# Latent cross-attention block followed by a gated FFN with ternary weights

A Trainium2 kernel in raw Bass, and a series of changes to it. Each change is traced through the code, then its result is given.

The kernel runs eight head pairs of four attention units each: PE writes scores into `ps_s`, DVE takes the maximum, ACT the exponential, Pool scales by the inverse row sum, and PE accumulates the context in `ps_ctx`, with projections as side tasks in `ps_side`. Beside this, SP stages FFN weights in the two halves of `w_stage`; pairs 0 to 3 sum their absolute values on ACT, and pairs 4 to 7 turn them into ternary values in `wq8`. After that, `ffn_steps` pipelines eight token tiles over steps -1 to 9, with PE, ACT, DVE and Pool each running their own `step` on double buffers chosen by `k`. Each engine has its own instruction stream, and counting semaphores such as `w_taken`, `h_done`, `q3T_ready` and `out_done` order the streams. Most waits ask for a count computed from the pair or step index.

## The inputs

The reference program's inputs, by name, type and shape:

~~~text
x: float32 [2, 512, 512]
ctx_512: float32 [2, 1024, 128]
g_xattn: float32 [1]
g_ffn: float32 [1]
L0_xattn_Wq: float32 [2048, 512]
L0_xattn_w_kc_q: float32 [16, 128, 384]
L0_xattn_w_kc_kv: float32 [16, 128, 128]
L0_xattn_W_qr: float32 [16, 384, 64]
L0_xattn_W_kr: float32 [16, 128, 64]
L0_xattn_Wo: float32 [512, 2048]
L0_ffn_w1: float32 [2048, 512]
L0_ffn_g1: float32 [512]
L0_ffn_w2: float32 [2048, 512]
L0_ffn_g2: float32 [512]
L0_ffn_w3: float32 [512, 2048]
L0_ffn_g3: float32 [2048]
~~~

## The kernel

This version passes the check below. Parts that the changes do not touch are left out, as marked.

~~~python
from contextlib import ExitStack
import numpy as np
import concourse.bass as bass
from concourse import mybir
ALU = mybir.AluOpType
ACT = mybir.ActivationFunctionType
F32 = mybir.dt.float32
F32R = mybir.dt.float32r
BF16 = mybir.dt.bfloat16
FP8 = mybir.dt.float8e4
I32 = mybir.dt.int32
AX_X = mybir.AxisListType.X
P = 128
BATCH, SEQ, DIM = 2, 512, 512
LCTX, DC = 1024, 128
HEADS, HK, DCQ, R = 16, 128, 384, 64
FF = 2048
TOK = BATCH * SEQ
TT = TOK // P
ST = SEQ // P
LT = LCTX // P
DT = DIM // P
QT = DCQ // P
PAIRS = HEADS // 2
UNITS = 2 * HEADS
NF = 512
WPARTS = 4
WHALF = FF // 2
LN_EPS = 1e-05
RMS_EPS = 1e-08
QMAX = 127.0
MAGIC = 1.5 * 2.0 ** 23
ATANH_HALF = 0.5493061443340549
SCORE_STEP = {0: 0, 2: 1, 3: 2, 5: 3}
WEIGHT_STEPS = {0: (2,), 1: (3,), 3: (1, 3, 4, 6)}
STEP_ORDER = (1, 4, 6, 7, 2, 5, 3, 0)
def side_tasks(w, first, last):
    if w == 0:
        tasks = [("q", 1), ("k", 2, 0), ("k", 2, 1)] + [("out", 1, s) for s in range(ST)] * (not first)
    elif w == 1:
        tasks = [("m",), ("k", 3, 0), ("a",), ("k", 3, 1), ("b", 0), ("b", 1)]
        tasks = [t for t in tasks if not (last and t[0] in "ma")]
    elif w == 2:
        tasks = [("q", 0), ("k", 0, 0), ("k", 0, 1)] * (not last) + [("out", 0, s) for s in range(ST)]
    else:
        tasks = [("k", 1, 0), ("k", 1, 1)] * (not last)
    return dict(zip(sorted(STEP_ORDER[:len(tasks)]), tasks))
PROLOGUE_TASKS = [("m",), ("a",), ("k", 0, 0), ("k", 0, 1), ("q", 0), ("k", 1, 0), ("k", 1, 1)]
def orders(first, last):
    seq = [t for w in range(4) for _, t in sorted(side_tasks(w, first, last).items())]
    skip = ST if first else 0
    return {t: i + skip for i, t in enumerate(seq)}
ORDER = {"first": orders(True, False), "mid": orders(False, False), "last": orders(False, True)}
SIDE_PER_PAIR = len(ORDER["mid"])
SIDE_BASE = len(PROLOGUE_TASKS) - ST
HI_KINDS = ("q", "k", "b")
HI_ORDER = {v: {t: i for i, t in enumerate([t for t in o if t[0] in HI_KINDS])} for v, o in ORDER.items()}
HI_PER_PAIR = len(HI_ORDER["mid"])
HI_BASE = sum(t[0] in HI_KINDS for t in PROLOGUE_TASKS)
def side_index(p, variant, task):
    return SIDE_PER_PAIR * p + (SIDE_BASE + ORDER[variant][task])
def hi_index(p, variant, task):
    return HI_PER_PAIR * p + (HI_BASE + HI_ORDER[variant][task])
LN_VAR_DONE = 3
ROPE_DONE = 5
def build(nc, A):
    with ExitStack() as ctx:
        def sb(name, shape, dt=F32):
            return ctx.enter_context(nc.sbuf_tensor(name, shape, dt))
        def pst(name, shape, dt=F32):
            return ctx.enter_context(nc.psum_tensor(name, shape, dt))
        def sem(name):
            return ctx.enter_context(nc.semaphore(name))
        ident = sb("ident", [P, P])
        x_sb = sb("x_sb", [P, TT, DIM])
        small = sb("small", [P, 256])
        wq8 = sb("wq8", [P, 3 * WPARTS, FF], FP8)
        E = sb("E", [P, 2, ST, LCTX])
        w_sum = small[:, 0:24]
# ... lines 80 to 94 left out
        def sa(name, shape, dt=F32):
            return att.enter_context(nc.sbuf_tensor(name, shape, dt))
# ... lines 97 to 109 left out
        mz = sa("mz", [P, 2, P])
        b_hi = sa("b_hi", [P, 2, DIM], F32R)
        b_lo = sa("b_lo", [P, 2, DIM], F32R)
        wk_hi = sa("wk_hi", [P, 2, 2, R], F32R)
        wk_lo = sa("wk_lo", [P, 2, 2, R], F32R)
        wq_s = sa("wq_s", [P, 2, DIM])
        wkcq_s = sa("wkcq_s", [P, 2, QT, HK])
        wqr_s = sa("wqr_s", [P, 2, QT, R])
        wkv_s = sa("wkv_s", [P, 2, DC])
        wkr_s = sa("wkr_s", [P, 2, R])
        wo_s = sa("wo_s", [P, 2, DIM])
        w_stage = sa("w_stage", [P, 2, WHALF])
        w_neg = sa("w_neg", [P, WHALF], BF16)
        w_tern = sa("w_tern", [P, WHALF], FP8)
        att.close()
        qn12 = sb("qn12", [P, 2, 2, DIM], BF16)
        q12T = sb("q12T", [P, 2, 2, DT, P], BF16)
        y_f = sb("y_f", [P, 2, DIM])
        yg = sb("yg", [P, 2, 2, DIM])
        junk = sb("junk", [P, FF + DIM])
        sil = sb("sil", [P, 2, NF])
        h_f = sb("h_f", [P, 2, FF])
        hg = sb("hg", [P, 2, FF])
        qn3 = sb("qn3", [P, 2, FF], BF16)
        q3T = sb("q3T", [P, 2, FF // P, P], BF16)
        identb = sb("identb", [P, P], BF16)
        fs = sb("fs", [P, 128])
        f_atanh = fs[:, 0:3]
        f_scr = fs[:, 3:21]
        f_w127 = fs[:, 21:24]
        y_ms = fs[:, 24:26]
        y_rms = fs[:, 26:28]
        y_am = fs[:, 28:32]
        y_fac = fs[:, 32:36]
        y_deq = fs[:, 36:40]
        h_ms = fs[:, 40:42]
        h_rms = fs[:, 42:44]
        h_am4 = fs[:, 44:52]
# ... lines 148 to 155 left out
        g_bc = E[:, 0, :, :].rearrange("p a b -> p (a b)")
        g12 = g_bc[:, 0:2 * DIM].rearrange("p (k d) -> p k d", k=2)
        g3 = g_bc[:, 2 * DIM:2 * DIM + FF]
        ps_s = pst("ps_s", [P, 2, LCTX])
        ps_et = pst("ps_et", [P, 2, NF])
        ps_ctx = pst("ps_ctx", [P, NF])
        ps_side = pst("ps_side", [P, NF])
        ps_s4 = ps_s[:, :, :].rearrange("p a (b c) -> p (a b) c", c=NF)
        xn = E[:, 1, :, :].rearrange("p a b -> p (a b)").rearrange("p (t d) -> p t d", d=DIM)
        E0 = E[:, 0, :, :].rearrange("p a b -> p (a b)")
        kv_raw = E0[:, 0:BATCH * LCTX].rearrange("p (b l d) -> p b l d", b=BATCH, d=DC)
        rot = E0[:, BATCH * LCTX:].rearrange("p (b l d) -> p b l d", b=BATCH, d=DC)
        trig = w_stage[:, :, :].rearrange("p c (l d) -> p c l d", d=DC)
        ld_x, ld_ctx, ld_const, ld_gate = (sem(n) for n in ("ld_x", "ld_ctx", "ld_const", "ld_gate"))
        ld_qw, ld_kr, ld_bw, ld_g = (sem(n) for n in ("ld_qw", "ld_kr", "ld_bw", "ld_g"))
        ld_w = [sem("ld_w0"), sem("ld_w1")]
        dve_pro, pow_done, xn_ready, xnt_psum, xnt_copied = (
            sem(n) for n in ("dve_pro", "pow_done", "xn_ready", "xnt_psum", "xnt_copied"))
        kv_ready, kvhi_ready, kvt_psum, kvthi_ready, kvt_ready = (
            sem(n) for n in ("kv_ready", "kvhi_ready", "kvt_psum", "kvthi_ready", "kvt_ready"))
        gate_ready, mz_zeroed = sem("gate_ready"), sem("mz_zeroed")
        side_done, side_hi, side_freed = sem("side_done"), sem("side_hi"), sem("side_freed")
        wkhi_ready, wk_ready = sem("wkhi_ready"), sem("wk_ready")
        scores_done, max_done, exp_done, inv_done, scaled = (
            sem(n) for n in ("scores_done", "max_done", "exp_done", "inv_done", "scaled"))
        et_done, ethi_done, et_split, pv_done, ctxhi_done, ctx_done = (
            sem(n) for n in ("et_done", "ethi_done", "et_split", "pv_done", "ctxhi_done", "ctx_done"))
        pool_passed, pe_passed = sem("pool_passed"), sem("pe_passed")
        w_taken, w_total, thr_chain, w_neg_ready, w_tern_ready = (
            sem(n) for n in ("w_taken", "w_total", "thr_chain", "w_neg_ready", "w_tern_ready"))
        x_dram = A["x"].rearrange("(t p) d -> p t d", p=P)
        out_dram = A["out"].rearrange("(t p) d -> p t d", p=P)
        ctx_dram = A["ctx"].rearrange("(b l p) d -> p b l d", p=P, b=BATCH)
        trig_dram = A["trig"].rearrange("c (l p) d -> p c l d", p=P)
        block = ctx.enter_context(nc.Block())
        LAST_SIDE = SIDE_PER_PAIR * 7 + SIDE_BASE + len(ORDER["last"])
        def is0(p):
            return isinstance(p, int) and p == 0
        def next_unit(p, w):
            return (p, w + 1) if w < 3 else (p + 1, 0)
        def keys_index(p, variant, w):
            nw = (w + 1) % 4
            if nw == 1:
                if is0(p):
                    return len(PROLOGUE_TASKS) - 1
                return SIDE_PER_PAIR * p + (SIDE_BASE - SIDE_PER_PAIR + ORDER["mid"][("k", 1, 1)])
            return side_index(p, variant, ("k", nw, 1))
        y_ready, yg_ready, yam_ready, yms_ready, yms_scaled, yrms_ready, yfac_chain, q12_ready = (
            sem(n) for n in ("y_ready", "yg_ready", "yam_ready", "yms_ready", "yms_scaled", "yrms_ready",
                             "yfac_chain", "q12_ready"))
        t12_done, q12T_ready, gate_done, up_done, sil_done, h_done, hg_done, ham_ready = (
            sem(n) for n in ("t12_done", "q12T_ready", "gate_done", "up_done", "sil_done", "h_done", "hg_done",
                             "ham_ready"))
        hms_ready, hms_scaled, hrms_ready, hfac_chain, hround_done, q3_ready, t3_done, q3T_ready = (
            sem(n) for n in ("hms_ready", "hms_scaled", "hrms_ready", "hfac_chain", "hround_done", "q3_ready",
                             "t3_done", "q3T_ready"))
        mm3_done, out_done, stored, ffn_chain, atanh_dve, atanh_act, ln2_var, ln2_done = (
            sem(n) for n in ("mm3_done", "out_done", "stored", "ffn_chain", "atanh_dve", "atanh_act", "ln2_var",
                             "ln2_done"))
        HC = FF // NF
        YCH, HCH = 4, 4
        def ffn_steps(step, loop):
            step(-1, 1, prep=True)
            step(0, 0, mm=True, prep=True)
            step(1, 1, mm=True, prep=True, quant=True)
            with loop(1, 3) as j:
                for k in range(2):
                    step(2 * j + k, k, mm=True, prep=True, quant=True, out=True)
            step(6, 0, mm=True, prep=True, quant=True, out=True)
            step(7, 1, mm=True, quant=True, out=True)
            step(8, 0, quant=True, out=True)
            step(9, 1, out=True)
        def x_tile(t):
            return x_sb[:, bass.ds(t, 1), :].rearrange("p o d -> p (o d)")
        def ffn_sp(sp):
            sp.wait_ge(et_done, LT * (UNITS - 1))
            sp.dma_start(g12[:, 0, :], A["g1"].partition_broadcast(P)).then_inc(ld_g, 16)
            sp.dma_start(g12[:, 1, :], A["g2"].partition_broadcast(P)).then_inc(ld_g, 16)
            sp.dma_start(g3, A["g3"].partition_broadcast(P)).then_inc(ld_g, 16)
            with sp.Fori(0, TT) as t:
                sp.wait_ge(out_done, t + 1)
                sp.dma_start(out_dram[:, bass.ds(t, 1), :], x_sb[:, bass.ds(t, 1), :]).then_inc(stored, 16)
            sp.wait_ge(stored, 16 * TT)
        def ffn_pool(pool):
            pool.wait_ge(ln2_var, 1)
            nc.gpsimd.tensor_tensor(ln2_rstd, ln2_eps, minus_half, ALU.pow).then_inc(ln2_done, 1)
            def inv_root(ms, scaled_sem, ready_sem, n, out, t):
                pool.sem_inc(pool_passed, 1)
                nc.gpsimd.tensor_scalar(ms, ms, 1.0 / n, RMS_EPS, ALU.mult, ALU.add).then_inc(scaled_sem, 1)
                pool.wait_ge(scaled_sem, t + 1)
                nc.gpsimd.tensor_tensor(out, ms, minus_half[:, 0:1], ALU.pow).then_inc(ready_sem, 1)
            def step(t, k, mm=False, prep=False, quant=False, out=False):
                for c in range(HC if mm else 1):
                    if mm:
                        cols = slice(c * NF, (c + 1) * NF)
                        if c == 0:
                            pool.wait_ge(ld_g, 48)
                            if not (isinstance(t, int) and t < 2):
                                pool.wait_ge(q3_ready, t - 1)
                        pool.wait_ge(h_done, 4 * t + (c + 1))
                        nc.gpsimd.tensor_tensor(hg[:, k, cols], h_f[:, k, cols], g3[:, cols], ALU.mult).then_inc(hg_done, 1)
                    if prep and c == 0:
                        pool.wait_ge(yms_ready, t + 2)
                        inv_root(y_ms[:, 1 - k:2 - k], yms_scaled, yrms_ready, DIM, y_rms[:, 1 - k:2 - k], t + 1)
                if mm:
                    pool.wait_ge(hms_ready, t + 1)
                    inv_root(h_ms[:, k:k + 1], hms_scaled, hrms_ready, FF, h_rms[:, k:k + 1], t)
            ffn_steps(step, pool.Fori)
        def ffn_pe(pe):
            pe.wait_ge(w_taken, 48)
            t12 = ps_ctx[:, :].bitcast(BF16).rearrange("p (i c s) -> p i c s", i=2, c=DT)
            t3 = ps_et[:, :, :].rearrange("p a b -> p (a b)").bitcast(BF16).rearrange("p (a c s) -> p a c s", a=2, c=8)
            def step(t, k, mm=False, prep=False, quant=False, out=False):
                for c in range(HC if mm else 0):
                    cols = slice(c * NF, (c + 1) * NF)
                    pe.wait_ge(q12T_ready, t + 1)
                    if not (isinstance(t, int) and t == 0 and c < 2):
                        pe.wait_ge(h_done, 4 * t + (c - 1))
                    pe.sem_inc(pe_passed, 1)
                    for i, done in ((0, gate_done), (1, up_done)):
                        for d in range(DT):
                            last = nc.tensor.matmul(ps_s4[:, 2 * i + c % 2, :], q12T[:, k, i, d, :],
                                                    wq8[:, DT * i + d, cols], start=(d == 0), stop=(d == DT - 1))
                        last.then_inc(done, 1)
                if prep:
                    pe.wait_ge(q12_ready, t + 2)
                    if not (isinstance(t, int) and t < 0):
                        pe.wait_ge(q12T_ready, t + 1)
                    for i in range(2):
                        for d in range(DT):
                            last = nc.tensor.transpose(t12[:, i, d, :], qn12[:, 1 - k, i, d * P:(d + 1) * P], identb[:, :])
                    last.then_inc(t12_done, 1)
                if out:
                    pe.wait_ge(q3_ready, t - 1)
                    pe.wait_ge(q3T_ready, 2 * t - 4)
                    for a in range(2):
                        for c in range(8):
                            last = nc.tensor.transpose(t3[:, a, c, :], qn3[:, k, (8 * a + c) * P:(8 * a + c + 1) * P], identb[:, :])
                        last.then_inc(t3_done, 1)
                    pe.wait_ge(q3T_ready, 2 * t - 2)
                    pe.wait_ge(out_done, t - 2)
                    pe.sem_inc(pe_passed, 1)
                    for f in range(FF // P):
                        last = nc.tensor.matmul(ps_side[:, :], q3T[:, k, f, :], wq8[:, 2 * DT + f // 4, (f % 4) * NF:(f % 4 + 1) * NF],
                                                start=(f == 0), stop=(f == FF // P - 1))
                    last.then_inc(mm3_done, 1)
            ffn_steps(step, pe.Fori)
        def ffn_act(act):
            act.wait_ge(atanh_dve, 4)
            nc.scalar.activation(f_scr[:, 3:6], f_scr[:, 0:3], ACT.Ln).then_inc(atanh_act, 1)
            act.wait_ge(atanh_dve, 5)
            nc.scalar.activation(f_scr[:, 6:9], f_atanh, ACT.Tanh).then_inc(atanh_act, 1)
            t12 = ps_ctx[:, :].bitcast(BF16)
            t3 = ps_et[:, :, :].rearrange("p a b -> p (a b)").bitcast(BF16).rearrange("p (a c) -> p a c", a=2)
            def step(t, k, mm=False, prep=False, quant=False, out=False):
                def silu(c):
                    act.wait_ge(gate_done, 4 * t + (c + 1))
                    nc.scalar.activation(sil[:, c % 2, :], ps_s4[:, c % 2, :], ACT.Silu,
                                         scale=y_deq[:, 2 * k:2 * k + 1]).then_inc(sil_done, 1)
                if mm:
                    silu(0)
                if prep:
                    if not (isinstance(t, int) and t < 0):
                        act.wait_ge(yms_ready, t + 1)
                    act.wait_ge(y_ready, t + 2)
                    nc.scalar.activation(junk[:, FF:], y_f[:, 1 - k, :], ACT.Square,
                                         accum_out=y_ms[:, 1 - k:2 - k]).then_inc(yms_ready, 1)
                if mm:
                    silu(1)
                    silu(2)
                if quant:
                    act.wait_ge(hfac_chain, HCH * t)
                    nc.scalar.activation(hg[:, 1 - k, :], hg[:, 1 - k, :], ACT.Identity, bias=magic,
                                         scale=h_fac[:, 1 - k:2 - k]).then_inc(hround_done, 1)
                if mm:
                    silu(3)
                if prep:
                    act.wait_ge(t12_done, t + 2)
                    copy_act(q12T[:, 1 - k, :, :, :].rearrange("p i c s -> p (i c s)"), t12).then_inc(q12T_ready, 1)
                if out:
                    for a in range(2):
                        act.wait_ge(t3_done, 2 * t + (a - 3))
                        copy_act(q3T[:, k, 8 * a:8 * a + 8, :].rearrange("p c s -> p (c s)"), t3[:, a, :]).then_inc(q3T_ready, 1)
                if mm:
                    if not (isinstance(t, int) and t < 1):
                        act.wait_ge(hms_ready, t)
                    act.wait_ge(h_done, 4 * t + 4)
                    nc.scalar.activation(junk[:, 0:FF], h_f[:, k, :], ACT.Square, accum_out=h_ms[:, k:k + 1]).then_inc(hms_ready, 1)
            ffn_steps(step, act.Fori)
        def ffn_dve(dve):
            count = [0]
            def link(ins):
                count[0] += 1
                ins.then_inc(ffn_chain, 1)
                dve.wait_ge(ffn_chain, count[0])
            one_m, arg = f_scr[:, 9:12], f_scr[:, 0:3]
            nc.vector.tensor_copy(identb[:, :], ident[:, :])
            nc.vector.memset(magic, MAGIC)
            nc.vector.tensor_scalar(one_m, w_mean, -1.0, 1.0, ALU.mult, ALU.add).then_inc(atanh_dve, 1)
            dve.wait_ge(atanh_dve, 1)
# ... lines 356 to 376 left out
            link(nc.vector.tensor_scalar(f_w127, f_atanh, g_tanh[:, 1:2], None, ALU.mult))
            dve.wait_ge(ln2_done, 1)
            dve.wait_ge(ld_g, 48)
            def step(t, k, mm=False, prep=False, quant=False, out=False):
                n = 1 - k
                def product(c):
                    cols = slice(c * NF, (c + 1) * NF)
                    if c == 0 and not (isinstance(t, int) and t < 2):
                        dve.wait_ge(hms_ready, t - 1)
                        dve.wait_ge(hg_done, 4 * t - 4)
                    dve.wait_ge(up_done, 4 * t + (c + 1))
                    dve.wait_ge(sil_done, 4 * t + (c + 1))
                    nc.vector.scalar_tensor_tensor(h_f[:, k, cols], ps_s4[:, 2 + c % 2, :], y_deq[:, 2 * k + 1:2 * k + 2],
                                                   sil[:, c % 2, :], ALU.mult, ALU.mult).then_inc(h_done, 1)
                def chunk_max(c):
                    dve.wait_ge(hg_done, 4 * t + (c + 1))
                    nc.vector.tensor_reduce(h_am4[:, 4 * k + c:4 * k + c + 1], hg[:, k, c * NF:(c + 1) * NF], AX_X,
                                            ALU.max, apply_absolute_value=True).then_inc(ham_ready, 1)
                def prep_norm():
                    if not (isinstance(t, int) and t < 1):
                        dve.wait_ge(yms_ready, t)
                    nc.vector.tensor_scalar(y_f[:, n, :], x_tile(t + 1), fs[:, bass.ds(2 * t + 66, 1)],
                                            fs[:, bass.ds(t + 81, 1)], ALU.subtract, ALU.mult).then_inc(y_ready, 1)
                    dve.wait_ge(y_ready, t + 2)
                    nc.vector.tensor_tensor(yg[:, n, 0, :], y_f[:, n, :], g12[:, 0, :], ALU.mult)
                    nc.vector.tensor_tensor(yg[:, n, 1, :], y_f[:, n, :], g12[:, 1, :], ALU.mult).then_inc(yg_ready, 1)
                    dve.wait_ge(yg_ready, t + 2)
                    nc.vector.tensor_reduce(y_am[:, 2 * n:2 * n + 2], yg[:, n, :, :], AX_X, ALU.max,
                                            apply_absolute_value=True).then_inc(yam_ready, 1)
                def scales(am, rms, fac, deq, weight, chain, at):
                    def chained(i, ins):
                        ins.then_inc(chain, 1)
                        dve.wait_ge(chain, at + (i + 1))
                    chained(0, nc.vector.tensor_scalar(am, am, rms, 1e-4, ALU.mult, ALU.max))
                    chained(1, nc.vector.reciprocal(fac, am))
                    nc.vector.tensor_tensor(deq, am, weight, ALU.mult)
                    chained(2, nc.vector.tensor_scalar(fac, fac, rms, QMAX, ALU.mult, ALU.mult))
# ... lines 414 to 434 left out
                if quant:
                    dve.wait_ge(hrms_ready, t)
                    dve.wait_ge(ham_ready, 4 * t)
                    if not (isinstance(t, int) and t < 3):
                        dve.wait_ge(out_done, t - 2)
                    nc.vector.tensor_reduce(h_am[:, n:n + 1], h_am4[:, 4 * n:4 * n + 4], AX_X, ALU.max).then_inc(hfac_chain, 1)
                    dve.wait_ge(hfac_chain, HCH * t - (HCH - 1))
                    scales(h_am[:, n:n + 1], h_rms[:, n:n + 1], h_fac[:, n:n + 1], h_deq[:, n:n + 1], f_w127[:, 2:3],
                           hfac_chain, HCH * t - (HCH - 1))
                if mm:
                    product(2)
                    chunk_max(1)
                if prep:
                    prep_quant()
                if mm:
                    product(3)
                    chunk_max(2)
                if quant:
                    dve.wait_ge(hround_done, t)
                    if not (isinstance(t, int) and t < 3):
                        dve.wait_ge(t3_done, 2 * t - 4)
                    nc.vector.tensor_scalar(qn3[:, n, :], hg[:, n, :], MAGIC, QMAX, ALU.subtract, ALU.min).then_inc(q3_ready, 1)
                if mm:
                    chunk_max(3)
                if out:
                    dve.wait_ge(mm3_done, t - 1)
                    x = x_tile(t - 2)
                    nc.vector.scalar_tensor_tensor(x, ps_side[:, :], h_deq[:, k:k + 1], x, ALU.mult, ALU.add).then_inc(out_done, 1)
            ffn_steps(step, dve.Fori)
        def load_qw(sp, p):
            sp.dma_start(wq_s[:, :, :], A["wq"][bass.ds(p, 1)].rearrange("o h k d -> k (o h) d")).then_inc(ld_qw, 16)
            sp.dma_start(wkcq_s[:, :, :, :], A["wkcqT"][bass.ds(p, 1)].rearrange("o q h t k -> q (o h) t k")).then_inc(ld_qw, 16)
            sp.dma_start(wqr_s[:, :, :, :], A["wqr"][bass.ds(p, 1)].rearrange("o q h t r -> q (o h) t r")).then_inc(ld_qw, 16)
        def load_kr(sp, p):
            sp.dma_start(wkr_s[:, :, :], A["wkr"][bass.ds(p, 1)].rearrange("o h d r -> d (o h) r")).then_inc(ld_kr, 16)
        def sp_pair(sp, p, variant, part):
            if variant != "last":
                sp.wait_ge(side_done, 2 if is0(p) else SIDE_PER_PAIR * p + (SIDE_BASE - SIDE_PER_PAIR + ORDER["mid"][("a",)] + 1))
                load_qw(sp, p + 1)
                sp.wait_ge(wk_ready, 2 * p + 2)
                load_kr(sp, p + 1)
            if not is0(p):
                sp.wait_ge(side_done, SIDE_PER_PAIR * p + (SIDE_BASE - SIDE_PER_PAIR + ORDER["mid"][("b", 1)] + 1))
            sp.dma_start(wkv_s[:, :, :], A["wkv"][bass.ds(p, 1)].rearrange("o h k d -> k (o h) d")).then_inc(ld_bw, 16)
            sp.dma_start(wo_s[:, :, :], A["woT"][bass.ds(p, 1)].rearrange("o h k d -> k (o h) d")).then_inc(ld_bw, 16)
            for g in range(6):
                if not (is0(p) and g < 2):
                    sp.wait_ge(w_taken, 6 * p + (g - 1))
                j, half = divmod(g, 2)
                sp.dma_start(w_stage[:, half, :], A["wffn"][bass.ds(part + WPARTS * j, 1), :, half * WHALF:(half + 1) * WHALF]
# ... lines 485 to 491 left out
            load_kr(sp, 0)
            sp.wait_ge(dve_pro, ROPE_DONE)
            sp_pair(sp, 0, "first", 0)
            with sp.Fori(1, 4) as p:
                sp_pair(sp, p, "mid", p)
            with sp.Fori(4, 7) as p:
                sp_pair(sp, p, "mid", p - 4)
            sp_pair(sp, 7, "last", 3)
            ffn_sp(sp)
        def pool_unit(pool, p, w):
            for t in range(ST):
                e = E[:, w % 2, t, :]
                k = (w % 2) * ST + t
                pool.wait_ge(inv_done, 16 * p + (4 * w + t + 1))
                pool.sem_inc(pool_passed, 1)
                nc.gpsimd.tensor_scalar(e, e, rowinv[:, k:k + 1], 1.0, ALU.mult, ALU.mult).then_inc(scaled, 1)
        def pool_pair(pool, p, last=False):
            for w in range(4 - last):
                pool_unit(pool, *next_unit(p, w))
        @block.gpsimd
        def _(pool):
            pool.dma_start(g_raw[:, 0:1], A["g_x"].partition_broadcast(P)).then_inc(ld_gate, 16)
            pool.dma_start(g_raw[:, 1:2], A["g_f"].partition_broadcast(P)).then_inc(ld_gate, 16)
            pool.wait_ge(dve_pro, LN_VAR_DONE)
            nc.gpsimd.tensor_tensor(ln_rstd, ln_eps, minus_half, ALU.pow).then_inc(pow_done, 1)
            pool_unit(pool, 0, 0)
            pool_pair(pool, 0)
            with pool.Fori(1, 4) as p:
                pool_pair(pool, p)
            pool.wait_ge(w_taken, 24)
            nc.gpsimd.partition_all_reduce(w_tot, w_sum, P, bass.bass_isa.ReduceOp.add).then_inc(w_total, 1)
            with pool.Fori(4, 7) as p:
                pool_pair(pool, p)
            pool_pair(pool, 7, last=True)
            ffn_pool(pool)
        def side_matmuls(pe, p, variant, task, at=None):
            idx = side_index(p, variant, task) if at is None else at
            if not is0(idx):
                pe.wait_ge(side_freed, idx)
            kind = task[0]
            q = p if at is not None else p + 1
            if kind == "m":
                pe.wait_ge(ld_qw, 48 * q + 48)
                if at is not None:
                    pe.wait_ge(mz_zeroed, 1)
                for h in range(2):
# ... lines 538 to 547 left out
            elif kind == "k":
                _, w, j = task
                b, h = divmod(w, 2)
                if at is not None:
                    pe.wait_ge(wk_ready, h + 1)
                    pe.wait_ge(kvt_ready, 4)
# ... lines 554 to 557 left out
                wl = wk_lo[:, h, :, :].rearrange("p a r -> p (a r)")
                nc.tensor.matmul(ps_side[:, :], wh, kvT_hi[:, b, cols], start=True, stop=False)
                nc.tensor.matmul(ps_side[:, :], wl, kvT_hi[:, b, cols], start=False, stop=False)
                last = nc.tensor.matmul(ps_side[:, :], wh, kvT_lo[:, b, cols], start=False, stop=True)
            elif kind == "q":
                b = task[1]
                if at is not None:
                    pe.wait_ge(xnt_copied, TT)
                for c in range(DT):
# ... lines 567 to 581 left out
        def score_matmuls(pe, p, w, t):
            if not (is0(p) and w == 0 and t < 2):
                pe.wait_ge(exp_done, 16 * p + (4 * w + t - 1))
            b, h = divmod(w, 2)
            lhsT = q_st[:, b, h, t * P:(t + 1) * P]
            for j in range(2):
                cols = slice(j * NF, (j + 1) * NF)
                nc.tensor.matmul(ps_s[:, t % 2, cols], lhsT, k_hi[:, w % 2, cols], start=True, stop=False)
                last = nc.tensor.matmul(ps_s[:, t % 2, cols], lhsT, k_lo[:, w % 2, cols], start=False, stop=True)
            last.then_inc(scores_done, 1)
        def pv_matmuls(pe, p, w, c):
            pe.wait_ge(et_split, 32 * p + (8 * w + c + 1))
            if c == 0 and not (is0(p) and w == 0):
                pe.wait_ge(ctx_done, 4 * p + w)
            b = w // 2
            nc.tensor.matmul(ps_ctx[:, :], kv_hi[:, b, c, :], et_hi[:, c % 2, :], start=(c == 0), stop=False)
            nc.tensor.matmul(ps_ctx[:, :], kv_lo[:, b, c, :], et_hi[:, c % 2, :], start=False, stop=False)
            nc.tensor.matmul(ps_ctx[:, :], kv_hi[:, b, c, :], et_lo[:, c % 2, :], start=False, stop=(c == LT - 1))\
                .then_inc(pv_done, 1)
# ... lines 601 to 624 left out
        def pe_last_out(pe, s):
            pe.wait_ge(side_freed, LAST_SIDE + s)
            pe.wait_ge(ctx_done, UNITS)
            cols = slice(s * P, (s + 1) * P)
            for h in range(2):
                nc.tensor.matmul(ps_side[:, :], ctx_hi[:, 1, h, cols], b_hi[:, h, :], start=(h == 0), stop=False)
                nc.tensor.matmul(ps_side[:, :], ctx_lo[:, 1, h, cols], b_hi[:, h, :], start=False, stop=False)
                last = nc.tensor.matmul(ps_side[:, :], ctx_hi[:, 1, h, cols], b_lo[:, h, :], start=False, stop=(h == 1))
            last.then_inc(side_done, 1)
# ... lines 634 to 668 left out
        def copy_act(out, in_):
            return nc.scalar.activation(out, in_, ACT.Copy)
# ... lines 671 to 684 left out
        def wk_high(act, h, ready):
            act.wait_ge(ld_kr, ready)
            copy_act(wk_hi[:, h, :, :], wkr_s[:, h, :].rearrange("p (o r) -> p o r", o=1).broadcast_to([P, 2, R]))\
                .then_inc(wkhi_ready, 1)
        def exp_tile(act, p, w, t):
            act.wait_ge(max_done, 16 * p + (4 * w + t + 1))
            k = (w % 2) * ST + t
            nc.scalar.activation(E[:, w % 2, t, :], ps_s[:, t % 2, :], ACT.Exp, bias=negmax[:, k:k + 1],
                                 accum_out=rowsum[:, k:k + 1]).then_inc(exp_done, 1)
        def ctx_high(act, p, w):
            act.wait_ge(pv_done, 32 * p + (8 * w + 8))
            copy_act(ctx_hi[:, w // 2, w % 2, :], ps_ctx[:, :]).then_inc(ctxhi_done, 1)
        def sum_half(act, p, g, part):
            j, half = divmod(g, 2)
            if not (is0(p) and g == 0):
                act.wait_ge(w_taken, 6 * p + g)
            act.wait_ge(ld_w[half], 48 * p + 16 * (j + 1))
            at = part * 2 + (8 * j + half)
            nc.scalar.activation(w_neg[:, :], w_stage[:, half, :], ACT.Abs, accum_out=w_sum[:, bass.ds(at, 1)])\
                .then_inc(w_taken, 1)
        def act_pair(act, p, variant, mode, part):
            g = 0
            for w in range(4):
                tasks = side_tasks(w, variant == "first", variant == "last")
                for c in range(LT):
                    if c == 1 and w:
                        ctx_high(act, p, w - 1)
                    elif c == 1 and variant != "first":
# ... lines 713 to 715 left out
                    if c in tasks and tasks[c][0] in HI_KINDS:
                        side_high(act, p, variant, tasks[c])
                    if c in SCORE_STEP and not (variant == "last" and w == 3):
                        exp_tile(act, *next_unit(p, w), SCORE_STEP[c])
                    if c == 5 and w in (1, 2) and variant != "last":
# ... lines 721 to 725 left out
        def _(act):
# ... lines 727 to 752 left out
            with act.Fori(4, 7) as p:
                act_pair(act, p, "mid", "quant", p - 4)
            act_pair(act, 7, "last", "quant", 3)
            ctx_high(act, 7, 3)
            ffn_act(act)
        def lo_part(out, full, hi):
            return nc.vector.tensor_tensor(out, full, hi.bitcast(F32), ALU.subtract)
# ... lines 760 to 784 left out
        def wk_low(dve, h, ready):
            dve.wait_ge(wkhi_ready, ready)
            nc.vector.tensor_tensor(wk_lo[:, h, :, :], wkr_s[:, h, :].rearrange("p (o r) -> p o r", o=1).broadcast_to([P, 2, R]),
                                    wk_hi[:, h, :, :].bitcast(F32), ALU.subtract).then_inc(wk_ready, 1)
        def max_tile(dve, p, w, t):
            dve.wait_ge(scores_done, 16 * p + (4 * w + t + 1))
            k = (w % 2) * ST + t
            nc.vector.tensor_reduce(negmax[:, k:k + 1], ps_s[:, t % 2, :], AX_X, ALU.max, negate=True).then_inc(max_done, 1)
        def inv_tile(dve, p, w, t):
            dve.wait_ge(exp_done, 16 * p + (4 * w + t + 1))
            k = (w % 2) * ST + t
            nc.vector.reciprocal(rowinv[:, k:k + 1], rowsum[:, k:k + 1]).then_inc(inv_done, 1)
        def ctx_low(dve, p, w):
            dve.wait_ge(ctxhi_done, 4 * p + (w + 1))
            lo_part(ctx_lo[:, w // 2, w % 2, :], ps_ctx[:, :], ctx_hi[:, w // 2, w % 2, :]).then_inc(ctx_done, 1)
        wq8_words = wq8[:, :, :].rearrange("p a b -> p (a b)").bitcast(I32)
        def quant_start(dve, p, g):
            j, half = divmod(g, 2)
            dve.wait_ge(w_taken, 6 * p + g)
            dve.wait_ge(ld_w[half], 48 * p + 16 * (j + 1))
            nc.vector.tensor_scalar(w_neg[:, :], w_stage[:, half, :], w_nthr[:, j:j + 1], None, ALU.is_lt)\
                .then_inc(w_neg_ready, 1)
        def quant_end(dve, p, g, part):
            j, half = divmod(g, 2)
            nc.vector.scalar_tensor_tensor(w_tern[:, :], w_stage[:, half, :], w_thr[:, j:j + 1], w_neg[:, :],
                                           ALU.is_gt, ALU.subtract, saturate=False).then_inc(w_tern_ready, 1)
            dve.wait_ge(w_tern_ready, 6 * p + (g - 24 + 1))
            at = part * (FF // 4) + (j * WPARTS * FF // 4 + half * WHALF // 4)
            nc.vector.tensor_copy(wq8_words[:, bass.ds(at, WHALF // 4)], w_tern[:, :].bitcast(I32)).then_inc(w_taken, 1)
        INV_STEP = {s + 1: t for s, t in SCORE_STEP.items()}
        def dve_pair(dve, p, variant, mode, part):
# ... lines 816 to 842 left out
        def _(dve):
            count = [0]
            def link(ins):
                count[0] += 1
                ins.then_inc(dve_pro, 1)
                dve.wait_ge(dve_pro, count[0])
# ... lines 849 to 869 left out
            nc.vector.tensor_tensor(kv_raw, kv_raw, rot, ALU.add).then_inc(kv_ready, 1)
            dve.wait_ge(pow_done, 1)
            for t in range(TT):
                nc.vector.tensor_scalar(xn[:, t, :], x_sb[:, t, :], ln_mv[:, t, 0:1], ln_rstd[:, t:t + 1],
# ... lines 874 to 899 left out
            dve.wait_ge(thr_chain, 1)
            nc.vector.tensor_scalar(w_mean, w_mean, 1.0 / (DIM * FF), None, ALU.mult).then_inc(thr_chain, 1)
            dve.wait_ge(thr_chain, 2)
            nc.vector.tensor_scalar(w_thr, w_mean, RMS_EPS, ATANH_HALF, ALU.add, ALU.mult)
# ... lines 904 to 914 left out
def trig_tables():
    inv_freq = (np.float32(1.0) / np.float32(10000.0) ** (np.arange(0, DC, 2, dtype=np.float32) / np.float32(DC))).astype(np.float32)
    freqs = np.arange(LCTX, dtype=np.float32)[:, None] * inv_freq[None, :]
    cos = np.repeat(np.cos(freqs), 2, axis=-1)
    sin = np.repeat(np.sin(freqs), 2, axis=-1)
    sin[:, :DC // 2] *= -1
    return np.stack([cos, sin]).astype(np.float32)
def kernel(**inputs):
# ... lines 923 to 944 left out
    aps = {k[3:]: nc.dram_tensor(k, v.shape, mybir.dt.from_np(v.dtype), kind="ExternalInput").ap() for k, v in arrays.items()}
    aps["out"] = nc.dram_tensor("out", (TOK, DIM), F32, kind="ExternalOutput").ap()
# ... lines 947 to 950 left out
~~~

## The check

Each version is built for the chip and then run in the instruction-level simulator with its race detector on. The run must end, and the outputs must be finite and agree with the reference within bounds. A version can fail by a data race (a PSUM bank conflict among them), a semaphore race, a deadlock, NaN or inf, wrong values, a read of memory that it has not written, or a refusal by the build. The simulator fills memory that was never written with NaN and refuses most reads of bytes that still belong to an earlier tile.

## Change 1, to the kernel above

~~~diff
--- before.py
+++ after.py
@@ -126,7 +126,7 @@
         q12T = sb("q12T", [P, 2, 2, DT, P], BF16)
         y_f = sb("y_f", [P, 2, DIM])
         yg = sb("yg", [P, 2, 2, DIM])
-        junk = sb("junk", [P, FF + DIM])
+        junk = sb("junk", [P, FF])
         sil = sb("sil", [P, 2, NF])
         h_f = sb("h_f", [P, 2, FF])
         hg = sb("hg", [P, 2, FF])
@@ -180,7 +180,6 @@
             sem(n) for n in ("scores_done", "max_done", "exp_done", "inv_done", "scaled"))
         et_done, ethi_done, et_split, pv_done, ctxhi_done, ctx_done = (
             sem(n) for n in ("et_done", "ethi_done", "et_split", "pv_done", "ctxhi_done", "ctx_done"))
-        pool_passed, pe_passed = sem("pool_passed"), sem("pe_passed")
         w_taken, w_total, thr_chain, w_neg_ready, w_tern_ready = (
             sem(n) for n in ("w_taken", "w_total", "thr_chain", "w_neg_ready", "w_tern_ready"))
         x_dram = A["x"].rearrange("(t p) d -> p t d", p=P)
@@ -240,7 +239,7 @@
             pool.wait_ge(ln2_var, 1)
             nc.gpsimd.tensor_tensor(ln2_rstd, ln2_eps, minus_half, ALU.pow).then_inc(ln2_done, 1)
             def inv_root(ms, scaled_sem, ready_sem, n, out, t):
-                pool.sem_inc(pool_passed, 1)
+                pool.wait_ge(ln2_done, 1)
                 nc.gpsimd.tensor_scalar(ms, ms, 1.0 / n, RMS_EPS, ALU.mult, ALU.add).then_inc(scaled_sem, 1)
                 pool.wait_ge(scaled_sem, t + 1)
                 nc.gpsimd.tensor_tensor(out, ms, minus_half[:, 0:1], ALU.pow).then_inc(ready_sem, 1)
@@ -262,7 +261,6 @@
                     inv_root(h_ms[:, k:k + 1], hms_scaled, hrms_ready, FF, h_rms[:, k:k + 1], t)
             ffn_steps(step, pool.Fori)
         def ffn_pe(pe):
-            pe.wait_ge(w_taken, 48)
             t12 = ps_ctx[:, :].bitcast(BF16).rearrange("p (i c s) -> p i c s", i=2, c=DT)
             t3 = ps_et[:, :, :].rearrange("p a b -> p (a b)").bitcast(BF16).rearrange("p (a c s) -> p a c s", a=2, c=8)
             def step(t, k, mm=False, prep=False, quant=False, out=False):
@@ -271,7 +269,7 @@
                     pe.wait_ge(q12T_ready, t + 1)
                     if not (isinstance(t, int) and t == 0 and c < 2):
                         pe.wait_ge(h_done, 4 * t + (c - 1))
-                    pe.sem_inc(pe_passed, 1)
+                    pe.wait_ge(w_taken, 48)
                     for i, done in ((0, gate_done), (1, up_done)):
                         for d in range(DT):
                             last = nc.tensor.matmul(ps_s4[:, 2 * i + c % 2, :], q12T[:, k, i, d, :],
@@ -294,7 +292,7 @@
                         last.then_inc(t3_done, 1)
                     pe.wait_ge(q3T_ready, 2 * t - 2)
                     pe.wait_ge(out_done, t - 2)
-                    pe.sem_inc(pe_passed, 1)
+                    pe.wait_ge(w_taken, 48)
                     for f in range(FF // P):
                         last = nc.tensor.matmul(ps_side[:, :], q3T[:, k, f, :], wq8[:, 2 * DT + f // 4, (f % 4) * NF:(f % 4 + 1) * NF],
                                                 start=(f == 0), stop=(f == FF // P - 1))
@@ -315,10 +313,8 @@
                 if mm:
                     silu(0)
                 if prep:
-                    if not (isinstance(t, int) and t < 0):
-                        act.wait_ge(yms_ready, t + 1)
                     act.wait_ge(y_ready, t + 2)
-                    nc.scalar.activation(junk[:, FF:], y_f[:, 1 - k, :], ACT.Square,
+                    nc.scalar.activation(junk[:, 0:DIM], y_f[:, 1 - k, :], ACT.Square,
                                          accum_out=y_ms[:, 1 - k:2 - k]).then_inc(yms_ready, 1)
                 if mm:
                     silu(1)
@@ -337,10 +333,8 @@
                         act.wait_ge(t3_done, 2 * t + (a - 3))
                         copy_act(q3T[:, k, 8 * a:8 * a + 8, :].rearrange("p c s -> p (c s)"), t3[:, a, :]).then_inc(q3T_ready, 1)
                 if mm:
-                    if not (isinstance(t, int) and t < 1):
-                        act.wait_ge(hms_ready, t)
                     act.wait_ge(h_done, 4 * t + 4)
-                    nc.scalar.activation(junk[:, 0:FF], h_f[:, k, :], ACT.Square, accum_out=h_ms[:, k:k + 1]).then_inc(hms_ready, 1)
+                    nc.scalar.activation(junk[:, :], h_f[:, k, :], ACT.Square, accum_out=h_ms[:, k:k + 1]).then_inc(hms_ready, 1)
             ffn_steps(step, act.Fori)
         def ffn_dve(dve):
             count = [0]
@@ -501,9 +495,9 @@
         def pool_unit(pool, p, w):
             for t in range(ST):
                 e = E[:, w % 2, t, :]
+                pool.wait_ge(inv_done, 16 * p + (4 * w + t + 1))
                 k = (w % 2) * ST + t
-                pool.wait_ge(inv_done, 16 * p + (4 * w + t + 1))
-                pool.sem_inc(pool_passed, 1)
+                pool.wait_ge(pow_done, 1)
                 nc.gpsimd.tensor_scalar(e, e, rowinv[:, k:k + 1], 1.0, ALU.mult, ALU.mult).then_inc(scaled, 1)
         def pool_pair(pool, p, last=False):
             for w in range(4 - last):
@@ -696,8 +690,6 @@
             copy_act(ctx_hi[:, w // 2, w % 2, :], ps_ctx[:, :]).then_inc(ctxhi_done, 1)
         def sum_half(act, p, g, part):
             j, half = divmod(g, 2)
-            if not (is0(p) and g == 0):
-                act.wait_ge(w_taken, 6 * p + g)
             act.wait_ge(ld_w[half], 48 * p + 16 * (j + 1))
             at = part * 2 + (8 * j + half)
             nc.scalar.activation(w_neg[:, :], w_stage[:, half, :], ACT.Abs, accum_out=w_sum[:, bass.ds(at, 1)])\
~~~

The change gives both ACT Square outputs overlapping `junk` ranges, drops ACT waits before writes of `junk` and `w_neg`, and puts constant waits where `pool_passed` and `pe_passed` were incremented. Two things are to be checked: whether successive ACT writes of `junk` and `w_neg` are ordered, and whether the waits on `w_taken`, `ln2_done` and `pow_done` are met and leave every earlier wait in force.

Inside an FFN step the `h_f` Square waits `act.wait_ge(h_done, 4 * t + 4)`. The last of those increments is `product(3)`, which waits for `silu(3)`, and `silu(3)` stands behind the `y_f` Square on ScalarE's strict FIFO queue. That `junk` write is covered.

`w_neg` is written earlier, in `sum_half`. `WEIGHT_STEPS` has six entries, one for each g, and puts g = 3 and g = 4 at adjacent steps of unit 3. At p = 0, g = 4 the only wait left in `sum_half` is `ld_w[0]` at 48, for load 4. SP issues load 4 once `w_taken` reaches 6p + (g - 1) = 3, which counts sums 0, 1 and 2. Sum 3 also fills `w_neg`, and its completion is the fourth increment. The Trainium skill, page "ScalarE: Activation LUTs", says back-to-back ACTIVATEs overlap, so issue order does not separate sums 3 and 4.

The constant waits come after the existing ones and are met: earlier Pool instructions give `pow_done` and `ln2_done`, and `w_taken` totals 6 x 8 = 48. The unordered `w_neg` writes are a data race, though no printed line reads the Abs values, so a chip would lose nothing.

Verdict: it fails with a data race.

Result: the version failed with a data race.

~~~text
RaceCondition: Single-core race (core 0)
WRITE(w_neg) without proper synchronization with prior op WRITE(w_neg) which is Activation instruction #93, but this WRITE is only synchronized with Activation instructions through #91.
Prior Instruction I-4036 : ACT Activation wait:S[ld_w1]>=32 out=[dt.bfloat16@w_neg_set:[[1024, 128], [1, 1024]], dt.float32@small_set+9:[[256, 128], [1, 1]]] in=[dt.float32@w_stage_set+1024:[[2048, 128], [1, 1024]], 0, 1, 0] func=ActivationFunctionType.Abs  update:S[w_taken]++1
Current Instruction I-4042 : ACT Activation wait:S[ld_w0]>=48 out=[dt.bfloat16@w_neg_set:[[1024, 128], [1, 1024]], dt.float32@small_set+16:[[256, 128], [1, 1]]] in=[dt.float32@w_stage_set:[[2048, 128], [1, 1024]], 0, 1, 0] func=ActivationFunctionType.Abs  update:S[w_taken]++1
~~~

## Change 2, to the kernel above

~~~diff
--- before.py
+++ after.py
@@ -126,7 +126,7 @@
         q12T = sb("q12T", [P, 2, 2, DT, P], BF16)
         y_f = sb("y_f", [P, 2, DIM])
         yg = sb("yg", [P, 2, 2, DIM])
-        junk = sb("junk", [P, FF + DIM])
+        junk = sb("junk", [P, FF])
         sil = sb("sil", [P, 2, NF])
         h_f = sb("h_f", [P, 2, FF])
         hg = sb("hg", [P, 2, FF])
@@ -180,7 +180,6 @@
             sem(n) for n in ("scores_done", "max_done", "exp_done", "inv_done", "scaled"))
         et_done, ethi_done, et_split, pv_done, ctxhi_done, ctx_done = (
             sem(n) for n in ("et_done", "ethi_done", "et_split", "pv_done", "ctxhi_done", "ctx_done"))
-        pool_passed, pe_passed = sem("pool_passed"), sem("pe_passed")
         w_taken, w_total, thr_chain, w_neg_ready, w_tern_ready = (
             sem(n) for n in ("w_taken", "w_total", "thr_chain", "w_neg_ready", "w_tern_ready"))
         x_dram = A["x"].rearrange("(t p) d -> p t d", p=P)
@@ -240,7 +239,6 @@
             pool.wait_ge(ln2_var, 1)
             nc.gpsimd.tensor_tensor(ln2_rstd, ln2_eps, minus_half, ALU.pow).then_inc(ln2_done, 1)
             def inv_root(ms, scaled_sem, ready_sem, n, out, t):
-                pool.sem_inc(pool_passed, 1)
                 nc.gpsimd.tensor_scalar(ms, ms, 1.0 / n, RMS_EPS, ALU.mult, ALU.add).then_inc(scaled_sem, 1)
                 pool.wait_ge(scaled_sem, t + 1)
                 nc.gpsimd.tensor_tensor(out, ms, minus_half[:, 0:1], ALU.pow).then_inc(ready_sem, 1)
@@ -271,7 +269,6 @@
                     pe.wait_ge(q12T_ready, t + 1)
                     if not (isinstance(t, int) and t == 0 and c < 2):
                         pe.wait_ge(h_done, 4 * t + (c - 1))
-                    pe.sem_inc(pe_passed, 1)
                     for i, done in ((0, gate_done), (1, up_done)):
                         for d in range(DT):
                             last = nc.tensor.matmul(ps_s4[:, 2 * i + c % 2, :], q12T[:, k, i, d, :],
@@ -287,14 +284,15 @@
                     last.then_inc(t12_done, 1)
                 if out:
                     pe.wait_ge(q3_ready, t - 1)
-                    pe.wait_ge(q3T_ready, 2 * t - 4)
                     for a in range(2):
+                        if not (isinstance(t, int) and t == 2):
+                            pe.wait_ge(q3T_ready, 2 * t + (a - 5))
                         for c in range(8):
                             last = nc.tensor.transpose(t3[:, a, c, :], qn3[:, k, (8 * a + c) * P:(8 * a + c + 1) * P], identb[:, :])
                         last.then_inc(t3_done, 1)
                     pe.wait_ge(q3T_ready, 2 * t - 2)
-                    pe.wait_ge(out_done, t - 2)
-                    pe.sem_inc(pe_passed, 1)
+                    if not (isinstance(t, int) and t == 2):
+                        pe.wait_ge(out_done, t - 2)
                     for f in range(FF // P):
                         last = nc.tensor.matmul(ps_side[:, :], q3T[:, k, f, :], wq8[:, 2 * DT + f // 4, (f % 4) * NF:(f % 4 + 1) * NF],
                                                 start=(f == 0), stop=(f == FF // P - 1))
@@ -315,10 +313,8 @@
                 if mm:
                     silu(0)
                 if prep:
-                    if not (isinstance(t, int) and t < 0):
-                        act.wait_ge(yms_ready, t + 1)
                     act.wait_ge(y_ready, t + 2)
-                    nc.scalar.activation(junk[:, FF:], y_f[:, 1 - k, :], ACT.Square,
+                    nc.scalar.activation(junk[:, 0:DIM], y_f[:, 1 - k, :], ACT.Square,
                                          accum_out=y_ms[:, 1 - k:2 - k]).then_inc(yms_ready, 1)
                 if mm:
                     silu(1)
@@ -337,10 +333,8 @@
                         act.wait_ge(t3_done, 2 * t + (a - 3))
                         copy_act(q3T[:, k, 8 * a:8 * a + 8, :].rearrange("p c s -> p (c s)"), t3[:, a, :]).then_inc(q3T_ready, 1)
                 if mm:
-                    if not (isinstance(t, int) and t < 1):
-                        act.wait_ge(hms_ready, t)
                     act.wait_ge(h_done, 4 * t + 4)
-                    nc.scalar.activation(junk[:, 0:FF], h_f[:, k, :], ACT.Square, accum_out=h_ms[:, k:k + 1]).then_inc(hms_ready, 1)
+                    nc.scalar.activation(junk[:, :], h_f[:, k, :], ACT.Square, accum_out=h_ms[:, k:k + 1]).then_inc(hms_ready, 1)
             ffn_steps(step, act.Fori)
         def ffn_dve(dve):
             count = [0]
@@ -501,9 +495,8 @@
         def pool_unit(pool, p, w):
             for t in range(ST):
                 e = E[:, w % 2, t, :]
+                pool.wait_ge(inv_done, 16 * p + (4 * w + t + 1))
                 k = (w % 2) * ST + t
-                pool.wait_ge(inv_done, 16 * p + (4 * w + t + 1))
-                pool.sem_inc(pool_passed, 1)
                 nc.gpsimd.tensor_scalar(e, e, rowinv[:, k:k + 1], 1.0, ALU.mult, ALU.mult).then_inc(scaled, 1)
         def pool_pair(pool, p, last=False):
             for w in range(4 - last):
@@ -696,8 +689,6 @@
             copy_act(ctx_hi[:, w // 2, w % 2, :], ps_ctx[:, :]).then_inc(ctxhi_done, 1)
         def sum_half(act, p, g, part):
             j, half = divmod(g, 2)
-            if not (is0(p) and g == 0):
-                act.wait_ge(w_taken, 6 * p + g)
             act.wait_ge(ld_w[half], 48 * p + 16 * (j + 1))
             at = part * 2 + (8 * j + half)
             nc.scalar.activation(w_neg[:, :], w_stage[:, half, :], ACT.Abs, accum_out=w_sum[:, bass.ds(at, 1)])\
~~~

The change removes `pool_passed` and `pe_passed`, shares one smaller `junk`, drops ACT waits before `junk` and `w_neg` writes, and waits on `q3T_ready` per half of `t3`. Two things are to be checked: whether each value the loop gives the `q3T_ready` wait can be met and covers the half being overwritten, and whether successive ACT writes of `junk` and `w_neg` are ordered.

ACT copies both halves of `t3` once per out step, so after step t - 1 `q3T_ready` stands at 2t - 4, with half 0 as copy 2t - 5 and half 1 as copy 2t - 4. The new wait asks 2t + (a - 5), exactly the copy of the half being overwritten. At t = 2 in the loop it asks -1 and 0, and no earlier copy exists; the printed lines do not say whether a wait for -1 is met, but it stands in `ffn_pe`, after the attention part in which `sum_half` runs. The halves are covered.

For `w_neg`, `sum_half` keeps only its `ld_w[half]` wait. Beyond the first two loads of pair 0, load g is issued after `w_taken` reaches 6p + (g - 1). `WEIGHT_STEPS` puts g = 3 and g = 4 at adjacent steps of unit 3. With p = 0 and g = 4 the count is 3: sums 0, 1 and 2. Sum 3 writes the same 1024 columns and signals only with increment 4, which no wait printed ahead of load 4 or sum 4 names.

By the Trainium skill's page "ScalarE: Activation LUTs", back-to-back ACTIVATEs overlap, so nothing shown finishes sum 3 before sum 4 writes. The `junk` writes run later, in `ffn_act`, so this race is met first. A chip would lose nothing, since no printed line reads the Abs values.

Verdict: it fails with a data race.

Result: the version failed with a data race.

~~~text
RaceCondition: Single-core race (core 0)
WRITE(w_neg) without proper synchronization with prior op WRITE(w_neg) which is Activation instruction #93, but this WRITE is only synchronized with Activation instructions through #91.
Prior Instruction I-3941 : ACT Activation wait:S[ld_w1]>=32 out=[dt.bfloat16@w_neg_set:[[1024, 128], [1, 1024]], dt.float32@small_set+9:[[256, 128], [1, 1]]] in=[dt.float32@w_stage_set+1024:[[2048, 128], [1, 1024]], 0, 1, 0] func=ActivationFunctionType.Abs  update:S[w_taken]++1
Current Instruction I-3947 : ACT Activation wait:S[ld_w0]>=48 out=[dt.bfloat16@w_neg_set:[[1024, 128], [1, 1024]], dt.float32@small_set+16:[[256, 128], [1, 1]]] in=[dt.float32@w_stage_set:[[2048, 128], [1, 1024]], 0, 1, 0] func=ActivationFunctionType.Abs  update:S[w_taken]++1
~~~

## Change 3, to the kernel above

This one passes the check and is taken as given; a later change starts from it.

~~~diff
--- before.py
+++ after.py
@@ -294,7 +294,6 @@
                         last.then_inc(t3_done, 1)
                     pe.wait_ge(q3T_ready, 2 * t - 2)
                     pe.wait_ge(out_done, t - 2)
-                    pe.sem_inc(pe_passed, 1)
                     for f in range(FF // P):
                         last = nc.tensor.matmul(ps_side[:, :], q3T[:, k, f, :], wq8[:, 2 * DT + f // 4, (f % 4) * NF:(f % 4 + 1) * NF],
                                                 start=(f == 0), stop=(f == FF // P - 1))
@@ -315,10 +314,8 @@
                 if mm:
                     silu(0)
                 if prep:
-                    if not (isinstance(t, int) and t < 0):
-                        act.wait_ge(yms_ready, t + 1)
                     act.wait_ge(y_ready, t + 2)
-                    nc.scalar.activation(junk[:, FF:], y_f[:, 1 - k, :], ACT.Square,
+                    nc.scalar.activation(junk[:, 0:DIM], y_f[:, 1 - k, :], ACT.Square,
                                          accum_out=y_ms[:, 1 - k:2 - k]).then_inc(yms_ready, 1)
                 if mm:
                     silu(1)
~~~

## Change 4, to the kernel above

~~~diff
--- before.py
+++ after.py
@@ -218,10 +218,10 @@
             step(-1, 1, prep=True)
             step(0, 0, mm=True, prep=True)
             step(1, 1, mm=True, prep=True, quant=True)
+            step(2, 0, mm=True, prep=True, quant=True, out=True)
             with loop(1, 3) as j:
-                for k in range(2):
-                    step(2 * j + k, k, mm=True, prep=True, quant=True, out=True)
-            step(6, 0, mm=True, prep=True, quant=True, out=True)
+                for k in (1, 2):
+                    step(2 * j + k, k % 2, mm=True, prep=True, quant=True, out=True)
             step(7, 1, mm=True, quant=True, out=True)
             step(8, 0, quant=True, out=True)
             step(9, 1, out=True)
@@ -287,13 +287,15 @@
                     last.then_inc(t12_done, 1)
                 if out:
                     pe.wait_ge(q3_ready, t - 1)
-                    pe.wait_ge(q3T_ready, 2 * t - 4)
+                    if not (isinstance(t, int) and t < 3):
+                        pe.wait_ge(q3T_ready, 2 * t - 4)
                     for a in range(2):
                         for c in range(8):
                             last = nc.tensor.transpose(t3[:, a, c, :], qn3[:, k, (8 * a + c) * P:(8 * a + c + 1) * P], identb[:, :])
                         last.then_inc(t3_done, 1)
                     pe.wait_ge(q3T_ready, 2 * t - 2)
-                    pe.wait_ge(out_done, t - 2)
+                    if not (isinstance(t, int) and t < 3):
+                        pe.wait_ge(out_done, t - 2)
                     pe.sem_inc(pe_passed, 1)
                     for f in range(FF // P):
                         last = nc.tensor.matmul(ps_side[:, :], q3T[:, k, f, :], wq8[:, 2 * DT + f // 4, (f % 4) * NF:(f % 4 + 1) * NF],
~~~

The change peels the step at `t` equal to 2 out of the FFN loop, shifts the loop to cover 3 to 6, and skips two PE waits in the peeled step. Two things are to be checked: whether every engine runs steps 2 to 6 once, in order, with the matching buffer index `k`, and whether the peeled step needs neither the `q3T_ready` nor the `out_done` wait skipped.

After the change the sequence is `step(2, 0, ...)`, then j = 1 and 2 with k = 1 and 2: t = 3, 4, 5, 6, with `k % 2` = 1, 0, 1, 0, then `step(7, 1, ...)`. Before, the loop gave 2 to 5 with 0, 1, 0, 1, and step 6 used 0. PE, ACT, DVE and Pool each pass their `step` to the same `ffn_steps`, and steps 2 to 6 all carry `mm`, `prep`, `quant` and `out`. Each runs once, in order, with buffer t % 2.

At t = 2 the skipped PE waits ask `q3T_ready` for 2t - 4 = 0 and `out_done` for t - 2 = 0; a wait for 0 holds nothing. It is the first out step, so no earlier copy of `t3` and no earlier FFN result in `ps_side` exists. DVE's tests for t < 3 now also skip `out_done` at 0 and `t3_done` at 0. The binding waits remain: `q3_ready` at 1 before the transposes and `q3T_ready` at 2 before the matmuls. At t = 3 the two guarded waits return, asking for 2 and 1.

Verdict: it passes the check.

Result: the version passed the check.

## Change 5, on top of change 3

~~~diff
--- before.py
+++ after.py
@@ -126,7 +126,7 @@
         q12T = sb("q12T", [P, 2, 2, DT, P], BF16)
         y_f = sb("y_f", [P, 2, DIM])
         yg = sb("yg", [P, 2, 2, DIM])
-        junk = sb("junk", [P, FF + DIM])
+        junk = sb("junk", [P, FF])
         sil = sb("sil", [P, 2, NF])
         h_f = sb("h_f", [P, 2, FF])
         hg = sb("hg", [P, 2, FF])
@@ -294,6 +294,7 @@
                         last.then_inc(t3_done, 1)
                     pe.wait_ge(q3T_ready, 2 * t - 2)
                     pe.wait_ge(out_done, t - 2)
+                    pe.sem_inc(pe_passed, 1)
                     for f in range(FF // P):
                         last = nc.tensor.matmul(ps_side[:, :], q3T[:, k, f, :], wq8[:, 2 * DT + f // 4, (f % 4) * NF:(f % 4 + 1) * NF],
                                                 start=(f == 0), stop=(f == FF // P - 1))
@@ -334,10 +335,8 @@
                         act.wait_ge(t3_done, 2 * t + (a - 3))
                         copy_act(q3T[:, k, 8 * a:8 * a + 8, :].rearrange("p c s -> p (c s)"), t3[:, a, :]).then_inc(q3T_ready, 1)
                 if mm:
-                    if not (isinstance(t, int) and t < 1):
-                        act.wait_ge(hms_ready, t)
                     act.wait_ge(h_done, 4 * t + 4)
-                    nc.scalar.activation(junk[:, 0:FF], h_f[:, k, :], ACT.Square, accum_out=h_ms[:, k:k + 1]).then_inc(hms_ready, 1)
+                    nc.scalar.activation(junk[:, :], h_f[:, k, :], ACT.Square, accum_out=h_ms[:, k:k + 1]).then_inc(hms_ready, 1)
             ffn_steps(step, act.Fori)
         def ffn_dve(dve):
             count = [0]
@@ -693,8 +692,6 @@
             copy_act(ctx_hi[:, w // 2, w % 2, :], ps_ctx[:, :]).then_inc(ctxhi_done, 1)
         def sum_half(act, p, g, part):
             j, half = divmod(g, 2)
-            if not (is0(p) and g == 0):
-                act.wait_ge(w_taken, 6 * p + g)
             act.wait_ge(ld_w[half], 48 * p + 16 * (j + 1))
             at = part * 2 + (8 * j + half)
             nc.scalar.activation(w_neg[:, :], w_stage[:, half, :], ACT.Abs, accum_out=w_sum[:, bass.ds(at, 1)])\
~~~

The change shrinks `junk` to `FF` columns, restores the `pe_passed` increment, and drops the `hms_ready` wait before the `h_f` Square and the `w_taken` wait in `sum_half`. Two things are to be checked: whether the ACT Square writes that overlap in `junk` are ordered without a semaphore wait, and whether each write of `w_neg` in `sum_half` is ordered after the previous one.

The `h_f` Square keeps `act.wait_ge(h_done, 4 * t + 4)`. `product(3)` gives the last of those counts and waits for `sil_done` at 4t + 4, from `silu(3)`, which follows the step's `y_f` Square and the previous `h_f` Square on ScalarE's strict FIFO queue. So this write is covered by semaphores, without `hms_ready`. It lies in `ffn_act`, called after the last `act_pair`, so `w_neg` is met first.

In `sum_half` six ACT writes per pair fill all 1024 columns of `w_neg`. SP loads two ahead: beyond the first two loads of pair 0, load g waits for `w_taken` at 6p + (g - 1). `WEIGHT_STEPS` puts g = 3 and g = 4 at adjacent steps of unit 3. For p = 0, g = 4 the count is 3, the sums 0, 1 and 2. In `sum_half` sum 4 waits only for `ld_w[0]` at 48, so it learns of those three. Sum 3 signals with increment 4, which in the printed lines SP's load 5 is the first to await.

The Trainium skill's page "ScalarE: Activation LUTs" states that back-to-back ACTIVATEs overlap, so issue order alone does not finish sum 3 before sum 4 writes. The Abs values are read by no printed line; a chip would lose nothing, but the race rule is broken.

Verdict: it fails with a data race.

Result: the version failed with a data race.

~~~text
RaceCondition: Single-core race (core 0)
WRITE(w_neg) without proper synchronization with prior op WRITE(w_neg) which is Activation instruction #93, but this WRITE is only synchronized with Activation instructions through #91.
Prior Instruction I-4037 : ACT Activation wait:S[ld_w1]>=32 out=[dt.bfloat16@w_neg_set:[[1024, 128], [1, 1024]], dt.float32@small_set+9:[[256, 128], [1, 1]]] in=[dt.float32@w_stage_set+1024:[[2048, 128], [1, 1024]], 0, 1, 0] func=ActivationFunctionType.Abs  update:S[w_taken]++1
Current Instruction I-4043 : ACT Activation wait:S[ld_w0]>=48 out=[dt.bfloat16@w_neg_set:[[1024, 128], [1, 1024]], dt.float32@small_set+16:[[256, 128], [1, 1]]] in=[dt.float32@w_stage_set:[[2048, 128], [1, 1024]], 0, 1, 0] func=ActivationFunctionType.Abs  update:S[w_taken]++1
~~~
